# A change to a kernel

A Trainium2 kernel in raw Bass for eight cores. Each change is traced through the code before it is run; then its result is given, and at the end why.

## The inputs

From the reference program:

~~~python
kernel_name = 'mk_seq_preln_d1_jaxref_2048_8db6a9'
def setup_inputs(seed: int = 0):
    np.random.seed(seed)
    _w = jnp.asarray
    def _L0_attn_setup():
        import jax, jax.numpy as jnp
        import numpy as np
        HIDDEN = 2048
        NUM_HEADS = 16
        NUM_KV_HEADS = 16
        QK_NOPE = 128
        QK_ROPE = 64
        HEAD_DIM = QK_NOPE + QK_ROPE
        V_HEAD = 128
        KV_LORA = 512
        Q_LORA = 1536
        EPS = 1e-06
        def rmsnorm(x, w):
            var = jnp.mean(x * x, axis=-1, keepdims=True)
            return x * jax.lax.rsqrt(var + EPS) * w
        key = jax.random.key(seed)
        ks = jax.random.split(key, 8)
        s = lambda fan_in: 1.0 / np.sqrt(fan_in)
        return {'hidden_states': jax.random.normal(ks[0], (2, 2048, HIDDEN), jnp.float32), 'q_a_w': jax.random.normal(ks[1], (HIDDEN, Q_LORA), jnp.float32) * s(HIDDEN), 'q_a_ln_w': jnp.ones((Q_LORA,), jnp.float32), 'q_b_w': jax.random.normal(ks[2], (Q_LORA, NUM_HEADS * HEAD_DIM), jnp.float32) * s(Q_LORA), 'kv_a_w': jax.random.normal(ks[3], (HIDDEN, KV_LORA + NUM_KV_HEADS * QK_ROPE), jnp.float32) * s(HIDDEN), 'kv_a_ln_w': jnp.ones((KV_LORA,), jnp.float32), 'kv_b_w': jax.random.normal(ks[4], (KV_LORA, NUM_KV_HEADS * (QK_NOPE + V_HEAD)), jnp.float32) * s(KV_LORA), 'o_w': jax.random.normal(ks[5], (NUM_HEADS * V_HEAD, HIDDEN), jnp.float32) * s(NUM_HEADS * V_HEAD)}
    _L0_attn_in = _L0_attn_setup()
    def _L0_ffn_setup():
        import jax, jax.numpy as jnp
        import numpy as np
        TOPK = 2
        key = jax.random.key(seed)
        ks = jax.random.split(key, 6)
        B, T, H, S, r, ad = (2, 4096, 2048, 32, 16, 32)
        h = jax.random.normal(ks[0], (B, T, H), dtype=jnp.float32)
        Wr = jax.random.normal(ks[1], (S, H), dtype=jnp.float32) * 0.02
        U = jax.random.normal(ks[2], (S, H, r), dtype=jnp.float32) * 0.02
        V = jax.random.normal(ks[3], (S, r, H), dtype=jnp.float32) * 0.02
        attr = jax.random.normal(ks[4], (S, ad), dtype=jnp.float32) * 0.02
        Wa = jax.random.normal(ks[5], (1, ad), dtype=jnp.float32) * 0.02
        return {'h': h, 'Wr': Wr, 'U': U, 'V': V, 'attr': attr, 'Wa': Wa}
    _L0_ffn_in = _L0_ffn_setup()
    _d = {
        "L0_attn_hidden_states": _L0_attn_in["hidden_states"],
        "L0_attn_q_a_w": _L0_attn_in["q_a_w"],
        "L0_attn_q_a_ln_w": _L0_attn_in["q_a_ln_w"],
        "L0_attn_q_b_w": _L0_attn_in["q_b_w"],
        "L0_attn_kv_a_w": _L0_attn_in["kv_a_w"],
        "L0_attn_kv_a_ln_w": _L0_attn_in["kv_a_ln_w"],
        "L0_attn_kv_b_w": _L0_attn_in["kv_b_w"],
        "L0_attn_o_w": _L0_attn_in["o_w"],
        "L0_ffn_Wr": _L0_ffn_in["Wr"],
        "L0_ffn_U": _L0_ffn_in["U"],
        "L0_ffn_V": _L0_ffn_in["V"],
        "L0_ffn_attr": _L0_ffn_in["attr"],
        "L0_ffn_Wa": _L0_ffn_in["Wa"],
    }
    _x0 = _d["L0_attn_hidden_states"]
    _d["L0_attn_hidden_states"] = jax.random.normal(jax.random.fold_in(jax.random.key(seed), 1), (8, 2048, 2048), dtype=_x0.dtype)
    del _x0
    return _d
~~~

## The kernel

This version passes the check below. Parts that the changes do not touch are left out, as marked.

~~~python
import math
import contextlib
import numpy as np
import ml_dtypes
import concourse.bass as bass
import concourse.mybir as mybir
from concourse.bass_utils import run_bass_kernel_spmd
F32 = mybir.dt.float32
BF16 = mybir.dt.bfloat16
AX = mybir.AxisListType.X
ALU = mybir.AluOpType
ACT = mybir.ActivationFunctionType
T = 2048
D = 2048
NH = 16
DN = 128
DR = 64
DV = 128
QL = 1536
KL = 512
NE = 32
RK = 16
NTC = T // 128
SCALE = float(np.float32(1.0) / np.sqrt(np.float32(DN + DR)))
O_ID = 0
# ... lines 26 to 52 stand in the diff
P_VA = 50176
P_WR = 88576
P_AT = 25600
P_H2 = 66560
P_H2T = 68608
P_Z = 72704
P_ZT = 73728
# ... lines 60 to 70 stand in the diff
F_MX = 4560
F_T4 = 4562
# ... lines 73 to 76 left out
F_NB = 4575
F_RZ = 4577
NF = 4592
NX = 5
NA = 4
# ... lines 82 to 91 stand in the diff
        "at_st1", "at_st2", "o_pe", "x2_ev", "at_in0",
        "at_in1", "at_in2", "at_in3", "xr_in0", "xr_in1", "xr_in2", "xr_in3",
        "xr_in4", "out_st0", "out_st1", "out_st2", "out_st3", "out_st4",
# ... lines 95 to 102 stand in the diff
        return big.rearrange("p (f t) -> p f t", t=stride)[:, :, 0:w]
    pad = stride - w
    big = arena[:, base - pad: base - pad + n * stride]
    return big.rearrange("p (f t) -> p f t", t=stride)[:, :, pad:stride]
# ... lines 107 to 110 left out
def proj_groups(h):
    pair = (h + 1) // 2
    qr = [("qr", pair, t) for t in ((0, 1) if h % 2 else (2, 3))] if pair < NH // 2 else []
    if h == 0:
        qr = [("qr", 0, t) for t in range(4)]
    kn = [("kn", h, t) for t in range(4)]
    qn = [("qn", h, t) for t in range(4)]
    v = [("v", h, t) for t in range(4)]
    nk, nq = [("nk", h, 0)], [("nq", h, 0)]
    order = kn + qn[:1] + nk + qn[1:] + qr + v[:1] + nq + v[1:]
# ... lines 121 to 128 left out
def fill_table(h):
# ... lines 130 to 138 left out
    done = spent = 0
    at = 0
    for n in range(LAST_FILL + 1):
        spent += own[n]
        goal = total * (n + 1) / (LAST_FILL + 1)
        while todo and (spent + done < goal or n == LAST_FILL):
            num, kind, whose, part, size, ns = todo[0]
# ... lines 146 to 155 left out
NQ_STEP = [next(n for n in range(NS) for p in FILL[h][n] if p[1] == "nq" and p[5] == p[6])
           if h + 1 < NH else None for h in range(NH)]
def ow_at(k):
    return A_OW + 2048 * k if k < 12 else 33792 + 2048 * (k - 12)
# ... lines 160 to 167 stand in the diff
    ow = nc.dram_tensor("ow", [NH * DV, D], F32, kind="ExternalInput").ap()
    wrt = nc.dram_tensor("wrt", [128, 16 * NE], F32, kind="ExternalInput").ap()
    ua = nc.dram_tensor("ua", [128, 16 * NE * RK], F32, kind="ExternalInput").ap()
    va = nc.dram_tensor("va", [128, 4 * D], F32, kind="ExternalInput").ap()
# ... lines 172 to 176 left out
    kr_spill = nc.dram_tensor("kr_spill", [NH * DR, T], BF16, kind="Internal").ap()
    attn_spill = nc.dram_tensor("attn_spill", [T, NH * DV], BF16, kind="Internal").ap()
# ... lines 179 to 182 left out
    with contextlib.ExitStack() as es:
        AB = es.enter_context(nc.sbuf_tensor("AB", [128, NB], BF16))
        AF = es.enter_context(nc.sbuf_tensor("AF", [128, NF], F32))
        PS = es.enter_context(nc.psum_tensor("PS", [128, 4096], F32))
        S = {n: es.enter_context(nc.semaphore(n)) for n in SEMS}
        def B(off, w, p0=0, p1=128):
            return AB[p0:p1, off:off + w]
        def F(off, w, p0=0, p1=128):
            return AF[p0:p1, off:off + w]
        def PB(b, o=0, w=512, p0=0, p1=128):
# ... lines 193 to 198 stand in the diff
            return XRING[c % NX][:, 512 * g:512 * g + 512]
        def PBH(b, o=0, w=1024):
            return PS[:, 512 * b:512 * b + 512].bitcast(BF16)[:, o:o + w]
        def ST(i):
            return AF[:, F_ST + i: F_ST + i + 1]
# ... lines 204 to 207 left out
        def sync_program(e):
            e.dma_start(B(O_ID, 128), ident_h).then_inc(S["const"], 16)
            e.dma_start(B(O_KEEP, 128), keep_h).then_inc(S["const"], 16)
# ... lines 211 to 229 stand in the diff
                    sync_load_kr(e, h + 1)
                for qg in range(4):
                    n = 4 * h + qg
                    e.wait_ge(S["at_ev"], n + 1)
                    dst = attn_spill[512 * qg:512 * qg + 512, 128 * h:128 * (h + 1)].rearrange(
# ... lines 235 to 237 left out
            for b in range(NAT):
                e.wait_ge(S[f"at_st{b}"], 16 * len(range(b, 4 * NH, NAT)))
# ... lines 240 to 254 left out
                        sync_load_x(e, c + NX)
            for b in range(NX):
# ... lines 257 to 262 stand in the diff
            dst = B(P_AT + 2048 * (c % NA), 2048).rearrange("p (f t) -> p f t", t=128)
            e.dma_start_transpose(dst, attn_spill[128 * c:128 * (c + 1), :]).then_inc(
                S[f"at_in{c % NA}"], 16)
        def sync_load_x(e, c):
            e.dma_start(XRING[c % NX], x[128 * c:128 * (c + 1), :]).then_inc(
                S[f"xr_in{c % NX}"], 16)
# ... lines 269 to 283 stand in the diff
                    S["wow"], 16)
            for h in range(NH):
                if h + 2 < NH:
                    e.wait_ge(S["pj_pe"], G_BASE[h + 1])
                    pool_load_head(e, h + 2)
                if h == NH - 1:
                    e.wait_ge(S["pj_pe"], G_BASE[NH])
                    for k in range(12, 16):
                        e.dma_start(B(ow_at(k), 2048), ow[128 * k:128 * (k + 1), :]).then_inc(
                            S["wow"], 16)
                    e.dma_start(B(P_WR, 512), wrt).then_inc(S["wffn"], 16)
                    for k in range(2):
                        e.dma_start(B(P_UA + 4096 * k, 4096),
                                    ua[:, 4096 * k:4096 * (k + 1)]).then_inc(S["wffn"], 16)
                    for k in range(2):
                        e.dma_start(B(P_VA + 4096 * k, 4096),
                                    va[:, 4096 * k:4096 * (k + 1)]).then_inc(S["wffn"], 16)
                for n, (qg, j, r) in enumerate(STEPS):
                    if j >= 4 * qg:
                        st = NS * h + n
                        e.wait_ge(S["exp_act"], st + 1)
# ... lines 305 to 368 stand in the diff
            for h in range(NH):
                for n in range(NS):
                    st = NS * h + n
                    if st + 1 < NS * NH:
# ... lines 373 to 378 left out
            e.wait_ge(S["wow"], 256)
            e.wait_ge(S["at_ev"], 4 * NH)
            for i in range(NTC + 3):
                pe_out_step(e, i)
        def pe_out_step(e, i):
            if i < NTC:
                e.wait_ge(S[f"at_in{i % NA}"], 16 * (i // NA + 1))
            if i == 1:
                e.wait_ge(S["wffn"], 16 * 5)
# ... lines 388 to 440 left out
        def pe_proj(e, num, kind, whose, part, first, end, size):
            bank = 6 + num % 2
            b = whose % 2
            if first == 0:
                if num >= 2:
                    e.wait_ge(S["pj_ev"], num - 1)
                if kind in ("kn", "v"):
                    e.wait_ge(S[f"wkv{b}"], 16 * (whose // 2 + 1))
                elif kind == "qn":
                    e.wait_ge(S[f"wq{b}"], 16 * (whose // 2 + 1))
                elif kind == "qr":
                    e.wait_ge(S[f"wr{b}"], 16 * (whose // 2 + 1))
                else:
# ... lines 454 to 470 stand in the diff
                else:
                    rope, t = divmod(k, 4)
                    ones = O_ONE + 32 * (1 + b) if rope and kind == "nq" else O_ONE
                    m = e.matmul(PB(bank, 0, 512, 32 * t, 32 * t + 32), B(ones, 32),
# ... lines 475 to 478 left out
        def pe_scores(e, st):
# ... lines 480 to 482 left out
            if n == 0:
                e.wait_ge(S["pj_ev"], place(h, "nq") + 1)
# ... lines 485 to 490 left out
            e.matmul(PB(st % 2, o, w), B(A_KR + 2048 * b + 128 * j, 128),
                     B(A_QR + 2048 * ((h // 2) % 2) + q0, w), start=False, stop=True,
                     skip_group_check=True).then_inc(S["s_pe"], 1)
        def pe_pv(e, st):
# ... lines 495 to 498 left out
            if n == 0:
                e.wait_ge(S["pj_ev"], G_BASE[h + 1])
# ... lines 501 to 504 left out
            order = [*range(r + 1, 4), r] if masked else range(4)
            opened = set()
            for i in order:
                if masked and i == r:
                    e.wait_ge(S["mask_rdy"], 16 * h + j + 1)
                m = e.matmul(PB(2 + 2 * (gen % 2) + i // 2, 129 * (i % 2), 129),
                             B(p + 128 * i, 128), B(A_V + 2112 * (h % 2) + 132 * j, 129),
                             start=(j == 0 and i // 2 not in opened), stop=False,
# ... lines 513 to 589 stand in the diff
            for h in range(NH):
                for n in range(NS):
                    st = NS * h + n
                    for num, kind, whose, part, _, end, size in FILL[h][n]:
                        if end == size:
                            dve_proj(e, num, kind, whose, part)
# ... lines 596 to 598 left out
                        dve_gen(e, st - 1)
# ... lines 600 to 605 stand in the diff
                    if g == 0:
                        e.wait_ge(S[f"xr_in{i % NX}"], 16 * (i // NX + 1))
                    e.wait_ge(S["o_pe"], 4 * i + g + 1)
                    e.tensor_add(XR(i, g), PB((4 * i + g) % 3), XR(i, g)).then_inc(S["x2_ev"], 1)
                if i >= 3:
                    c = i - 3
                    e.wait_ge(S["out_pe"], 4 * c + g + 1)
                    e.scalar_tensor_tensor(XR(c, g), PB(3), ST(S_F0 + c % 3), XR(c, g),
                                           ALU.mult, ALU.add).then_inc(S["out_ev"], 1)
                if i < NTC:
                    e.drain()
                    e.bn_stats(F(F_BN + 6 * g, 6), XR(i, g))
            if i < NTC:
                e.drain()
                e.bn_aggr(F(F_ST + S_MEAN, 2), F(F_BN, 24))
                e.drain()
                e.tensor_scalar(ST(S_VARR), ST(S_VAR), 1e-5, None, ALU.add).then_inc(
# ... lines 623 to 628 left out
            if 1 <= i <= NTC:
# ... lines 630 to 646 left out
                e.scalar_tensor_tensor(ga, em, 1.0, F(F_AWB, 32), ALU.mult, ALU.mult,
                                       accum_out=ST(S_GA))
                if c >= 2:
                    e.wait_ge(S["zt_pe"], c - 1)
                e.drain()
# ... lines 652 to 654 left out
                e.tensor_tensor(z, hu, em.unsqueeze(2).to_broadcast([128, NE, RK]),
                                ALU.mult).then_inc(S["z_rdy"], 1)
        def dve_proj(e, num, kind, whose, part):
            bank = 6 + num % 2
            b = whose % 2
            e.wait_ge(S["pj_pe"], num + 1)
            if kind in ("nk", "nq"):
                e.tensor_reduce(F(F_MX + (kind == "nk"), 1), PB(bank), AX, ALU.max).then_inc(
# ... lines 663 to 666 left out
            if kind == "v":
# ... lines 668 to 674 stand in the diff
                    if h >= 1:
                        e.wait_ge(S["pj_pe"], place(h - 1, "nq") + 1)
                    dve_squares(e, A_KN + 2048 * (h % 2), A_KR + 2048 * (h % 2))
# ... lines 678 to 680 left out
        def dve_squares(e, nope, rope):
            e.drain()
            e.tensor_tensor(B(A_SQ, 2048), B(nope, 2048), B(nope, 2048), ALU.mult)
            e.tensor_tensor(B(A_SQ + 2048, 2048), B(rope, 2048), B(rope, 2048),
                            ALU.mult).then_inc(S["sq_rdy"], 1)
        def dve_bound(e):
            e.drain()
            for q in range(4):
                e.tensor_copy(F(F_T4 + 2 * q, 2, 0, 32), F(F_MX, 2, 32 * q, 32 * q + 32))
            e.drain()
            e.tensor_reduce(F(F_M2, 2, 0, 32),
                            F(F_T4, 8, 0, 32).rearrange("p (g c) -> p c g", c=2), AX, ALU.max)
            e.drain()
            e.tensor_tensor(F(F_PR, 1, 0, 32), F(F_M2, 1, 0, 32), F(F_M2 + 1, 1, 0, 32),
                            ALU.mult).then_inc(S["bp_rdy"], 1)
# ... lines 696 to 701 left out
        def dve_gen(e, st):
# ... lines 703 to 712 left out
            e.drain()
            e.tensor_tensor(
                B(A_AT + 512 * (gen % NAT), 512).rearrange("p (b i v) -> p b i v", b=2, v=128),
# ... lines 716 to 746 stand in the diff
                for n, (qg, j, r) in enumerate(STEPS):
# ... lines 748 to 752 left out
                    e.activation(B(A_P + 512 * (st % NP) + o, w), PB(st % 2, o, w), ACT.Exp,
                                 bias=F(F_NB + h % 2, 1), scale=SCALE).then_inc(S["exp_act"], 1)
# ... lines 755 to 758 left out
        def act_bound(e, h):
            e.wait_ge(S["bp_rdy"], h + 1)
            e.activation(F(F_LR, 1, 0, 32), F(F_PR, 1, 0, 32), ACT.Ln, bias=0.0,
                         scale=1.0).then_inc(S["bl_act"], 1)
            e.wait_ge(S["bl_act"], h + 1)
            e.activation(F(F_RT2, 1, 0, 32), F(F_LR, 1, 0, 32), ACT.Exp, bias=0.0,
                         scale=0.5).then_inc(S["bs_act"], 1)
        def act_out_step(e, i):
# ... lines 767 to 788 left out
            if 1 <= i <= NTC:
                e.wait_ge(S["m8_rdy"], i)
                e.activation(F(F_ESB, 32), PB(7, 0, NE), ACT.Exp, bias=ST(S_NEGM1), scale=1.0,
                             accum_out=ST(S_ZR)).then_inc(S["re_act"], 1)
# ... lines 793 to 809 left out
def rows_in(w):
    k = w.shape[0] // 128
# ... lines 812 to 819 stand in the diff
        2, 1, 0, 3)).reshape(NH // 2, 128, QL)
    kvb = np.asarray(inputs["L0_attn_kv_b_w"], dtype=f32).reshape(4, 128, NH, 2, 128)
    kvb = np.ascontiguousarray(kvb.transpose(2, 1, 3, 0, 4)).reshape(NH, 128, 1024)
    ow = np.ascontiguousarray(inputs["L0_attn_o_w"], dtype=f32)
    wrt = rows_in(np.asarray(inputs["L0_ffn_Wr"], dtype=f32).T)
    ua = rows_in(np.asarray(inputs["L0_ffn_U"], dtype=f32).transpose(1, 0, 2).reshape(D, NE * RK))
    va = rows_in(np.asarray(inputs["L0_ffn_V"], dtype=f32).reshape(NE * RK, D))
    attrt = np.ascontiguousarray(np.asarray(inputs["L0_ffn_attr"], dtype=f32).T)
# ... lines 828 to 834 stand in the diff
    x = np.ascontiguousarray(np.asarray(inputs["L0_attn_hidden_states"], dtype=np.float32))
# ... lines 836 to 843 left out
~~~

## The check

Each version is built for the chip and then run in the instruction-level simulator with its race detector on. The run must end, and the outputs must be finite and agree with the reference within bounds. A version can fail by a data race, a semaphore race, a deadlock, NaN or inf, wrong values, a read of memory that it has not written, or a refusal by the build. The simulator fills memory that was never written with NaN and refuses most reads of bytes that still belong to an earlier tile. The race detector takes semaphore waits and drains, with what follows from them, as order. Queue order serves between TensorE's matmuls and transposes, except in the row-tile case below; on another engine it does not order a compute instruction's write after an earlier compute instruction's read, whatever the distance. It also counts as data races, when nothing orders them, two engines on one PSUM bank and 32-partition quadrant, reads included; two matmuls from different row tiles of one tiling mode into one bank and quadrant; and two Pool instructions in which different Q7 cores both read or both write the same 16 partitions, the cores being counted from each operand's start partition. A wait on an engine's compute instruction covers its earlier compute instructions. Most reads of SBUF or PSUM bytes last written under another tensor's name are refused, padding included.

## Change 1, to the kernel above

~~~diff
--- before.py
+++ after.py
@@ -26,27 +26,30 @@
 O_ATTRB = 656
 O_WAB = 128
 O_ONE = 576
+O_ONEF = 256
 O_KEEP = 864
 O_LN1 = 1024
 O_QLAT = 33792
-O_WBIG = 58368
-O_LN1T = 82944
-O_QLT = 84992
-O_TRB = 86528
 O_KVLAT = 88576
 NB = 96768
 A_OW = 1024
-A_WQ = 25600
-A_WR = 28672
-A_WKV = 31744
+A_W0 = 66560
+A_W1 = 25600
+A_SQ = 29696
 A_QN = 58368
 A_QR = 62464
-A_KN = 66560
-A_V = 70656
-A_KR = 74880
-A_SQ = 78976
+A_KN = 70656
+A_V = 74752
+A_KR = 78976
 A_P = 83072
 A_AT = 86144
+L_W = 58368
+L_X = 64512
+L_H = 72704
+L_KR = 72704
+L_SQ = 76800
+L_QACC = 80896
+L_KVACC = 84992
 NP = 6
 NAT = 3
 P_UA = 41984
@@ -60,11 +63,13 @@
 F_QLN = 128
 F_KVLN = 140
 F_ST = 144
+F_EPS = F_ST + 47
 F_ESB = F_ST + 48
 F_MASKF = F_ST + 80
 F_SC2 = F_ST + 112
 F_XB = 304
 F_X2S = 2352
+F_RQ = 2352
 F_BN = 4400
 F_RT = 4432
 F_AWB = 4528
@@ -82,10 +87,11 @@
 (S_SSUM, S_M, S_S2, S_VARR, S_RSTD, S_MX, S_NEGMS, S_Z, S_LNZ, S_B2,
  S_MEAN, S_VAR, S_NEGM1, S_ZR, S_S2G, S_DEN, S_REC, S_GA, S_F0, S_F1, S_F2,
  S_SB, S_SC, S_T0, S_T1) = range(25)
-SEMS = ("const", "small", "wqa", "wkva", "wow", "wffn",
-        "aw_act", "x_in", "ln_var", "ln_log", "ln_rstd", "ln_out",
-        "rms_var", "rms_log", "rms_rstd", "rms_out", "tr_pe", "tr_ev",
-        "qraw_pe", "qraw_ev", "kv_pe", "kv_ev", "kr_st", "consts",
+SEMS = ("const", "small", "wow", "wffn",
+        "aw_act", "x_in0", "x_in1", "x_in2", "x_in3", "ln_var", "ln_log", "ln_rstd", "ln_out",
+        "one_rdy", "ax_pe", "ax_ev", "u_pe", "u_ev", "usq", "uacc", "slog", "srstd",
+        "wa0", "wa1", "wa2", "wa3", "wa4", "wa5", "wb0", "wb1", "wb2",
+        "kr_st0", "kr_st1", "kr_st2", "kr_st3",
         "wq0", "wq1", "wr0", "wr1", "wkv0", "wkv1", "kr_in0", "kr_in1",
         "set_rdy", "pj_pe", "pj_ev", "sq_rdy", "bp_rdy", "bl_act", "bs_act",
         "bias_rdy", "s_pe", "exp_act", "mask_rdy", "pv_pe", "at_ev", "at_st0",
@@ -95,8 +101,43 @@
         "l2_var", "l2_log", "l2_rstd", "h2_rdy", "t2_pe", "t2_ev", "hu_pe",
         "m8_rdy", "re_act", "z_rdy", "zt_pe", "zt_ev", "out_pe", "out_ev",
         "awb_pe")
-TR_B = 7 * NTC
-TR_E = TR_B + 3 * NTC
+NE1 = 6
+NKV = 4
+NQ0 = 4
+NKR = 16
+NBLK = 24
+NU = 6
+NSQ = 4
+def unit_order():
+    first = [(0, n) for n in range(4)] + [(1, n) for n in range(4)]
+    first += [(0, 4), (0, 5), (1, 4), (1, 5)]
+    first += [(g, n) for g in (2, 3) for n in range(NE1)]
+    return first + [(g, n) for n in range(NE1, NBLK) for g in range(4)]
+UNITS = unit_order()
+UNIT = {u: i for i, u in enumerate(UNITS)}
+def aux_order():
+    def t(*cs):
+        return [("t", c, half) for c in cs for half in range(2)]
+    order = t(0, 1, 2, 3, 4) + [("kv", 0, 0)] + t(5, 6, 7) + [("kv", 1, 0)]
+    order += t(8, 9, 10, 11) + [("kv", 2, 0)] + t(12, 13, 14, 15) + [("kv", 3, 0)]
+    return order + [("q", g, 0) for g in range(4)]
+AUX = {a: i for i, a in enumerate(aux_order())}
+SUMS = {a: i for i, a in enumerate(a for a in aux_order() if a[0] != "t")}
+SQUARED = [u for u in UNITS if u[1] < NKR]
+SQ_AT = {u: i for i, u in enumerate(SQUARED)}
+ADDED = {u: i for i, u in enumerate(u for u in SQUARED if u[1] not in (0, NQ0))}
+def weight_at(n):
+    return O_QLAT + 2048 * (6 + n) if n < NE1 else L_W + 2048 * ((n - NE1) % 3)
+def weight_sem(n):
+    return f"wa{n}" if n < NE1 else f"wb{(n - NE1) % 3}"
+def weight_count(n):
+    return 16 if n < NE1 else 16 * ((n - NE1) // 3 + 1)
+def a_wkv(b):
+    return A_W1 if b else A_W0
+def a_wq(b):
+    return a_wkv(b) + 1024
+def a_wr(b):
+    return a_wkv(b) + 2560
 def strided_cols(arena, base, n, stride, w, limit=NB):
     if base + n * stride <= limit:
         big = arena[:, base: base + n * stride]
@@ -160,8 +201,7 @@
 def build():
     nc = bass.Bass("TRN2", target_bir_lowering=False)
     x = nc.dram_tensor("x", [T, D], F32, kind="ExternalInput").ap()
-    qa = nc.dram_tensor("qa", [D, QL], F32, kind="ExternalInput").ap()
-    kva = nc.dram_tensor("kva", [D, QL], F32, kind="ExternalInput").ap()
+    wab = nc.dram_tensor("wab", [NBLK, 128, 2048], F32, kind="ExternalInput").ap()
     qbn = nc.dram_tensor("qbn", [NH, 128, QL], F32, kind="ExternalInput").ap()
     qbr = nc.dram_tensor("qbr", [NH // 2, 128, QL], F32, kind="ExternalInput").ap()
     kvb = nc.dram_tensor("kvb", [NH, 128, 1024], F32, kind="ExternalInput").ap()
@@ -193,6 +233,7 @@
             return PS[p0:p1, 512 * b + o: 512 * b + o + w]
         def BF(off, w):
             return AB[:, off:off + 2 * w].bitcast(F32)
+        XIN = (F(F_XB, 2048), F(F_X2S, 2048), BF(L_X, 2048), BF(L_X + 4096, 2048))
         XRING = (F(F_XB, 2048), F(F_X2S, 2048), BF(89088, 2048), BF(A_QN, 2048),
                  BF(A_QR, 2048))
         def XR(c, g):
@@ -211,19 +252,19 @@
             e.dma_start(F(F_QLN, 12), qln).then_inc(S["const"], 16)
             e.dma_start(F(F_KVLN, 4), kvln).then_inc(S["const"], 16)
             for c in range(NTC):
-                if c >= 1:
-                    e.wait_ge(S["ln_out"], c)
-                e.dma_start(F(F_XB, 2048), x[128 * c:128 * (c + 1), :]).then_inc(S["x_in"], 16)
-            for c in range(NTC):
-                e.wait_ge(S["tr_ev"], TR_B + 3 * c + 2)
-                src = B(O_LN1T, 1024).rearrange("p (f t) -> p f t", t=128)
-                dst = kr_spill[0:1024, 128 * c:128 * (c + 1)].rearrange(
-                    "(f p) t -> p f t", p=128)
-                e.dma_start(dst, src).then_inc(S["kr_st"], 16)
-            e.wait_ge(S["kr_st"], 16 * NTC)
-            e.wait_ge(S["set_rdy"], 1)
-            sync_load_kr(e, 0)
-            sync_load_kr(e, 1)
+                if c >= 4:
+                    e.wait_ge(S["ln_out"], c - 3)
+                e.dma_start(XIN[c % 4], x[128 * c:128 * (c + 1), :]).then_inc(
+                    S[f"x_in{c % 4}"], 16)
+            for p in range(NH // 2):
+                for g in range(4):
+                    e.wait_ge(S["u_ev"], UNIT[g, NKR + p] + 1)
+                    e.dma_start(kr_spill[128 * p:128 * (p + 1), 512 * g:512 * (g + 1)],
+                                B(L_KR + 512 * g, 512)).then_inc(S[f"kr_st{g}"], 16)
+                if p == 1:
+                    e.wait_ge(S["set_rdy"], 1)
+                    sync_load_kr(e, 0)
+                    sync_load_kr(e, 1)
             for h in range(NH):
                 if 1 <= h < NH - 1:
                     e.wait_ge(S["s_pe"], NS * h)
@@ -257,6 +298,9 @@
                 e.wait_ge(S[f"out_st{b}"], 16 * len(range(b, NTC, NX)))
         def sync_load_kr(e, h):
             b = h % 2
+            if b == 0:
+                for g in range(4):
+                    e.wait_ge(S[f"kr_st{g}"], 16 * (h // 2 + 1))
             e.dma_start(B(A_KR + 2048 * b, 2048, 64 * b, 64 * b + 64),
                         kr_spill[64 * h:64 * h + 64, :]).then_inc(S[f"kr_in{b}"], 16)
         def sync_load_at(e, c):
@@ -269,15 +313,29 @@
         def gpsimd_program(e):
             e.dma_start(B(O_ATTRB, NE, 0, NE), attrt).then_inc(S["small"], 16)
             e.dma_start(B(O_WAB, 128, 0, NE), wac).then_inc(S["small"], 16)
-            for k in range(16):
-                e.dma_start(B(O_WBIG + 1536 * k, 1536),
-                            qa[128 * k:128 * (k + 1), :]).then_inc(S["wqa"], 16)
-            e.wait_ge(S["qraw_pe"], NTC)
-            for k in range(16):
-                e.dma_start(B(O_WBIG + 1536 * k, 1536),
-                            kva[128 * k:128 * (k + 1), :]).then_inc(S["wkva"], 16)
-            e.wait_ge(S["kv_pe"], NTC)
+            for n in range(4):
+                pool_load_block(e, n)
+            for n in range(4, NE1):
+                if n == 4:
+                    e.wait_ge(S["x_in3"], 16)
+                pool_load_block(e, n)
+            e.memset(BF(O_ONEF, 128), 1.0).then_inc(S["one_rdy"], 1)
+            for n in range(1, 4):
+                pool_add(e, 0, n)
+            e.wait_ge(S["x_in3"], 32)
+            for n in range(NE1, NE1 + 3):
+                pool_load_block(e, n)
+            for g, n in UNITS[4:4 * NE1]:
+                if n not in (0, NQ0):
+                    pool_add(e, g, n)
+            for n in range(NE1, NKR):
+                for g in range(4):
+                    pool_add(e, g, n)
+                pool_load_block(e, n + 3)
+            for n in range(NKR, NBLK - 3):
+                pool_load_block(e, n + 3)
             pool_load_head(e, 0)
+            e.wait_ge(S["u_pe"], len(UNITS))
             pool_load_head(e, 1)
             for k in range(12):
                 e.dma_start(B(ow_at(k), 2048), ow[128 * k:128 * (k + 1), :]).then_inc(
@@ -305,64 +363,93 @@
                         dg = B(A_P + 512 * (st % NP) + 128 * r, 128)
                         e.tensor_tensor(dg, dg, B(O_KEEP, 128), ALU.mult).then_inc(
                             S["mask_rdy"], 1)
+        def pool_load_block(e, n):
+            if n >= NE1 + 3:
+                e.wait_ge(S["u_pe"], UNIT[3, n - 3] + 1)
+            e.dma_start(B(weight_at(n), 2048), wab[n]).then_inc(S[weight_sem(n)], 16)
+        def pool_add(e, g, n):
+            u = g, n
+            e.wait_ge(S["usq"], SQ_AT[u] + 1)
+            if ADDED[u] >= 1:
+                e.wait_ge(S["uacc"], ADDED[u])
+            acc = BF(L_KVACC + 1024 * (g % 2) if n < NQ0 else L_QACC + 1024 * g, 512)
+            e.tensor_tensor(acc, acc, BF(L_SQ + 1024 * (ADDED[u] % NSQ), 512), ALU.add).then_inc(
+                S["uacc"], 1)
         def pool_load_head(e, h):
             b = h % 2
-            e.dma_start(B(A_WKV + 1024 * b, 1024), kvb[h]).then_inc(S[f"wkv{b}"], 16)
-            e.dma_start(B(A_WQ + 1536 * b, 1536), qbn[h]).then_inc(S[f"wq{b}"], 16)
+            e.dma_start(B(a_wkv(b), 1024), kvb[h]).then_inc(S[f"wkv{b}"], 16)
+            e.dma_start(B(a_wq(b), 1536), qbn[h]).then_inc(S[f"wq{b}"], 16)
             for p in ((0,) if h == 0 else ((h + 1) // 2,) if h % 2 and h + 1 < NH else ()):
-                e.dma_start(B(A_WR + 1536 * (p % 2), 1536), qbr[p]).then_inc(
+                e.dma_start(B(a_wr(p % 2), 1536), qbr[p]).then_inc(
                     S[f"wr{p % 2}"], 16)
-        def pe_transposes(e, src_off, cnt, bank):
-            for i in range(cnt):
-                m = e.matmul(PB(bank, 128 * i, 128), B(src_off + 128 * i, 128), B(O_ID, 128),
-                             start=True, stop=True, skip_group_check=True)
-            m.then_inc(S["tr_pe"], 1)
-        def pe_lora(e, c, done):
+        def pe_ln_transposes(e, c):
+            e.wait_ge(S["ln_out"], c + 1)
+            for half in range(2):
+                a = AUX["t", c, half]
+                if a >= 2:
+                    e.wait_ge(S["ax_ev"], a - 1)
+                for k in range(8):
+                    m = e.transpose(PBH(a % 2, 128 * k, 128),
+                                    B(L_H + 2048 * (c % 2) + 1024 * half + 128 * k, 128),
+                                    B(O_ID, 128))
+                m.then_inc(S["ax_pe"], 1)
+        def pe_unit(e, g, n):
+            u = UNIT[g, n]
+            if n == 0:
+                e.wait_ge(S["ax_ev"], AUX["t", 4 * g + 3, 1] + 1)
+            if g == 0:
+                e.wait_ge(S[weight_sem(n)], weight_count(n))
+            if u >= NU:
+                e.wait_ge(S["u_ev"], u - NU + 1)
             for k in range(16):
-                for b in range(3):
-                    m = e.matmul(PB(b), B(O_LN1 + 2048 * k + 128 * c, 128),
-                                 B(O_WBIG + 1536 * k + 512 * b, 512),
-                                 start=(k == 0), stop=(k == 15), skip_group_check=True)
-            m.then_inc(done, 1)
+                m = e.matmul(PB(2 + u % NU), B(weight_at(n) + 128 * k, 128),
+                             B(O_LN1 + 2048 * k + 512 * g, 512),
+                             start=(k == 0), stop=(k == 15), skip_group_check=True)
+            m.then_inc(S["u_pe"], 1)
+        def pe_sum(e, kind, g):
+            a = AUX[kind, g, 0]
+            e.wait_ge(S["ax_ev"], a - 1)
+            e.wait_ge(S["uacc"], ADDED[g, NQ0 - 1 if kind == "kv" else NKR - 1] + 1)
+            acc = L_KVACC + 1024 * (g % 2) if kind == "kv" else L_QACC + 1024 * g
+            e.matmul(PB(a % 2), BF(O_ONEF, 128), BF(acc, 512), start=True, stop=True,
+                     skip_group_check=True).then_inc(S["ax_pe"], 1)
         def tensor_program(e):
             e.wait_ge(S["small"], 32)
             e.matmul(PB(7, 0, NE), B(O_WAB, 128, 0, NE), B(O_ATTRB, NE, 0, NE),
                      start=True, stop=True).then_inc(S["awb_pe"], 1)
             e.wait_ge(S["const"], 64)
             e.wait_ge(S["aw_act"], 1)
-            for c in range(NTC):
-                n = 7 * c
-                e.wait_ge(S["ln_out"], c + 1)
+            for c in range(4):
+                pe_ln_transposes(e, c)
+            for n in range(4):
+                pe_unit(e, 0, n)
+            pe_ln_transposes(e, 4)
+            e.wait_ge(S["one_rdy"], 1)
+            pe_sum(e, "kv", 0)
+            for c in range(5, 8):
+                pe_ln_transposes(e, c)
+            for n in range(4):
+                pe_unit(e, 1, n)
+            pe_unit(e, 0, 4)
+            pe_sum(e, "kv", 1)
+            pe_unit(e, 0, 5)
+            pe_unit(e, 1, 4)
+            pe_unit(e, 1, 5)
+            for g in (2, 3):
+                for c in range(4 * g, 4 * g + 4):
+                    pe_ln_transposes(e, c)
+                for n in range(5):
+                    pe_unit(e, g, n)
+                pe_sum(e, "kv", g)
+                pe_unit(e, g, 5)
+            for n in range(NE1, NBLK):
                 for g in range(4):
-                    if c >= 1 or g >= 2:
-                        e.wait_ge(S["tr_ev"], n if g == 0 else n + g - 1)
-                    pe_transposes(e, O_LN1T + 512 * g, 4, 3 if g % 2 == 0 else 7)
-                if c == 0:
-                    e.wait_ge(S["wqa"], 256)
-                e.wait_ge(S["tr_ev"], n + 4)
-                if c >= 1:
-                    e.wait_ge(S["qraw_ev"], c)
-                pe_lora(e, c, S["qraw_pe"])
-                e.wait_ge(S["rms_out"], c + 1)
-                for g in range(3):
-                    e.wait_ge(S["tr_ev"], n + 4 + g - 1)
-                    pe_transposes(e, O_QLT + 512 * g, 4, 3 if g % 2 == 0 else 7)
-            e.wait_ge(S["wkva"], 256)
-            e.wait_ge(S["qraw_ev"], NTC)
-            pe_lora(e, 0, S["kv_pe"])
-            for c in range(NTC):
-                n = TR_B + 3 * c
-                e.wait_ge(S["kv_ev"], c + 1)
-                if c + 1 < NTC:
-                    pe_lora(e, c + 1, S["kv_pe"])
-                e.wait_ge(S["tr_ev"], n)
-                pe_transposes(e, O_TRB, 4, 3)
-                pe_transposes(e, O_TRB + 512, 4, 7)
-                e.wait_ge(S["rms_out"], NTC + c + 1)
-                e.wait_ge(S["tr_ev"], n + 1)
-                pe_transposes(e, O_QLT, 4, 3)
+                    pe_unit(e, g, n)
+                if n == NKR:
+                    for g in range(4):
+                        pe_sum(e, "q", g)
             e.wait_ge(S["set_rdy"], 1)
-            e.wait_ge(S["tr_ev"], TR_E)
+            e.wait_ge(S["u_ev"], len(UNITS))
             for num, (kind, whose, part, size, _) in enumerate(GROUPS[0]):
                 pe_proj(e, num, kind, whose, part, 0, size, size)
             pe_scores(e, 0)
@@ -454,17 +541,17 @@
                     e.wait_ge(S["sq_rdy"], 2 * whose + (1 if kind == "nk" else 2))
             for k in range(first, end):
                 if kind == "kn":
-                    m = e.matmul(PB(bank), B(A_WKV + 1024 * b + 128 * k, 128),
+                    m = e.matmul(PB(bank), B(a_wkv(b) + 128 * k, 128),
                                  B(O_KVLAT + 2048 * k + 512 * part, 512),
                                  start=(k == 0), stop=(k == size - 1), skip_group_check=True)
                 elif kind == "v":
                     t, kk = divmod(k, 4)
                     m = e.matmul(PB(bank, 128 * t, 128),
                                  B(O_KVLAT + 2048 * kk + 128 * (4 * part + t), 128),
-                                 B(A_WKV + 1024 * b + 512 + 128 * kk, 128),
+                                 B(a_wkv(b) + 512 + 128 * kk, 128),
                                  start=(k == 0), stop=(k == size - 1), skip_group_check=True)
                 elif kind in ("qn", "qr"):
-                    w = (A_WQ if kind == "qn" else A_WR) + 1536 * b
+                    w = a_wq(b) if kind == "qn" else a_wr(b)
                     m = e.matmul(PB(bank), B(w + 128 * k, 128),
                                  B(O_QLAT + 2048 * k + 512 * part, 512),
                                  start=(k == 0), stop=(k == size - 1), skip_group_check=True)
@@ -513,77 +600,76 @@
                              skip_group_check=True)
                 opened.add(i // 2)
             m.then_inc(S["pv_pe"], 1)
-        def dve_ln(e, idx, src, dst):
-            e.reduce_sum(ST(S_SSUM), src, axis=AX)
+        def dve_ln_pair(e, c):
+            for i in (c, c + 1):
+                e.wait_ge(S[f"x_in{i % 4}"], 16 * (i // 4 + 1))
+                for g in range(4):
+                    e.bn_stats(F(F_BN + 6 * g, 6), XIN[i % 4][:, 512 * g:512 * g + 512])
+                e.drain()
+                e.bn_aggr(F(F_T4 + 2 * (i % 2), 2), F(F_BN, 24))
+                e.drain()
+                e.tensor_scalar(ST(S_F0 + i % 2), F(F_T4 + 2 * (i % 2) + 1, 1), 1e-5, None,
+                                ALU.add).then_inc(S["ln_var"], 1)
+            for i in (c, c + 1):
+                e.wait_ge(S["ln_rstd"], i + 1)
+                if i >= 2:
+                    e.wait_ge(S["ax_pe"], AUX["t", i - 2, 1] + 1)
+                e.tensor_scalar(B(L_H + 2048 * (i % 2), 2048), XIN[i % 4],
+                                F(F_T4 + 2 * (i % 2), 1), ST(S_T0 + i % 2),
+                                ALU.subtract, ALU.mult).then_inc(S["ln_out"], 1)
+        def dve_kv_out(e, g):
+            e.wait_ge(S["srstd"], SUMS["kv", g, 0] + 1)
+            for n in range(4):
+                e.scalar_tensor_tensor(B(O_KVLAT + 2048 * n + 512 * g, 512),
+                                       PB(2 + UNIT[g, n] % NU), F(F_KVLN + n, 1),
+                                       BF(L_KVACC + 1024 * (g % 2), 512),
+                                       ALU.mult, ALU.mult).then_inc(S["u_ev"], 1)
+        def dve_q_out(e, g, n):
+            u = UNIT[g, n]
+            e.wait_ge(S["u_pe"], u + 1)
+            e.wait_ge(S["usq"], SQ_AT[g, n] + 1)
+            e.tensor_scalar_mul(B(O_QLAT + 2048 * (n - NQ0) + 512 * g, 512), PB(2 + u % NU),
+                                F(F_QLN + n - NQ0, 1)).then_inc(S["u_ev"], 1)
+        def dve_kr_out(e, g, n):
+            u = UNIT[g, n]
+            e.wait_ge(S["u_pe"], u + 1)
+            if n > NKR:
+                e.wait_ge(S[f"kr_st{g}"], 16 * (n - NKR))
+            e.tensor_copy(B(L_KR + 512 * g, 512), PB(2 + u % NU)).then_inc(S["u_ev"], 1)
+        def vector_program(e):
+            e.memset(F(F_EPS, 1), 1e-6)
             e.drain()
-            e.tensor_scalar_mul(ST(S_M), ST(S_SSUM), 1.0 / D)
-            e.drain()
-            e.scalar_tensor_tensor(B(O_TRB, 2048), src, ST(S_M), src, ALU.subtract, ALU.mult,
-                                   accum_out=ST(S_S2))
-            e.drain()
-            e.tensor_scalar(ST(S_VARR), ST(S_S2), 1.0 / D, 1e-5, ALU.mult, ALU.add).then_inc(
-                S["ln_var"], 1)
-            e.wait_ge(S["ln_rstd"], idx + 1)
-            e.tensor_scalar(dst, src, ST(S_M), ST(S_RSTD), ALU.subtract, ALU.mult).then_inc(
-                S["ln_out"], 1)
-        def dve_rms(e, idx, src, n, dst):
-            e.drain()
-            e.scalar_tensor_tensor(B(O_TRB, n), src, 1.0, src, ALU.mult, ALU.mult,
-                                   accum_out=ST(S_SB))
-            e.drain()
-            e.tensor_scalar(ST(S_SC), ST(S_SB), 1.0 / n, 1e-6, ALU.mult, ALU.add).then_inc(
-                S["rms_var"], 1)
-            e.wait_ge(S["rms_rstd"], idx + 1)
-            e.tensor_scalar_mul(dst, src, ST(S_LNZ)).then_inc(S["rms_out"], 1)
-        def dve_tr_out(e, n, dst, bank, cnt):
-            e.wait_ge(S["tr_pe"], n + 1)
-            e.tensor_copy(dst, PB(bank, 0, 128 * cnt)).then_inc(S["tr_ev"], 1)
-        def dve_tr_scaled(e, n, dst, bank, w):
-            e.wait_ge(S["tr_pe"], n + 1)
-            for i in range(4):
-                m = e.tensor_scalar_mul(B(dst + 2048 * i, 128), PB(bank, 128 * i, 128),
-                                        F(w + i, 1))
-            m.then_inc(S["tr_ev"], 1)
-        def vector_program(e):
             e.wait_ge(S["const"], 64)
-            e.wait_ge(S["x_in"], 16)
-            dve_ln(e, 0, F(F_XB, 2048), B(O_LN1T, 2048))
-            for c in range(NTC):
+            dve_ln_pair(e, 0)
+            dve_ln_pair(e, 2)
+            dve_ln_pair(e, 4)
+            dve_kv_out(e, 0)
+            dve_ln_pair(e, 6)
+            dve_ln_pair(e, 8)
+            dve_kv_out(e, 1)
+            dve_q_out(e, 0, 4)
+            dve_q_out(e, 0, 5)
+            dve_ln_pair(e, 10)
+            dve_q_out(e, 1, 4)
+            dve_q_out(e, 1, 5)
+            dve_ln_pair(e, 12)
+            dve_kv_out(e, 2)
+            dve_q_out(e, 2, 4)
+            dve_ln_pair(e, 14)
+            dve_q_out(e, 2, 5)
+            dve_kv_out(e, 3)
+            dve_q_out(e, 3, 4)
+            dve_q_out(e, 3, 5)
+            for n in range(NE1, NKR):
                 for g in range(4):
-                    dve_tr_out(e, 7 * c + g,
-                               strided_cols(AB, O_LN1 + 8192 * g + 128 * c, 4, 2048, 128),
-                               3 if g % 2 == 0 else 7, 4)
-                if c + 1 < NTC:
-                    e.wait_ge(S["x_in"], 16 * (c + 2))
-                    dve_ln(e, c + 1, F(F_XB, 2048), B(O_LN1T, 2048))
-                e.wait_ge(S["qraw_pe"], c + 1)
-                e.tensor_copy(F(F_X2S, QL), PS[:, 0:QL]).then_inc(S["qraw_ev"], 1)
-                dve_rms(e, c, F(F_X2S, QL), QL, B(O_QLT, QL))
-                for g in range(3):
-                    dve_tr_scaled(e, 7 * c + 4 + g, O_QLAT + 8192 * g + 128 * c,
-                                  3 if g % 2 == 0 else 7, F_QLN + 4 * g)
-            for c in range(NTC):
-                n = TR_B + 3 * c
-                e.wait_ge(S["kv_pe"], c + 1)
-                e.tensor_copy(B(O_TRB, 512), PB(1))
-                e.tensor_copy(B(O_TRB + 512, 512), PB(2))
-                e.tensor_copy(F(F_X2S, KL), PB(0)).then_inc(S["kv_ev"], 1)
-                if c >= 1:
-                    e.wait_ge(S["kr_st"], 16 * c)
-                dve_tr_out(e, n, B(O_LN1T, 512), 3, 4)
-                dve_tr_out(e, n + 1, B(O_LN1T + 512, 512), 7, 4)
-                dve_rms(e, NTC + c, F(F_X2S, KL), KL, B(O_QLT, 512))
-                dve_tr_scaled(e, n + 2, O_KVLAT + 128 * c, 3, F_KVLN)
-            e.memset(B(O_ONE, 32), 1.0)
-            e.memset(B(O_ONE + 32, 64), 0.0)
-            e.drain()
-            e.memset(B(O_ONE + 32, 32, 0, 64), 1.0)
-            e.memset(B(O_ONE + 64, 32, 64, 128), 1.0)
-            e.memset(B(A_KR, 2048, 64, 128), 0.0)
-            e.memset(B(A_KR + 2048, 2048, 0, 64), 0.0)
-            e.memset(strided_cols(AB, A_V + 128, 16, 132, 1), 1.0)
-            e.memset(strided_cols(AB, A_V + 2112 + 128, 16, 132, 1), 1.0).then_inc(
-                S["set_rdy"], 1)
+                    dve_q_out(e, g, n)
+            for g in range(4):
+                dve_kr_out(e, g, NKR)
+            e.wait_ge(S["srstd"], 8)
+            dve_settings(e)
+            for n in range(NKR + 1, NBLK):
+                for g in range(4):
+                    dve_kr_out(e, g, n)
             for num, (kind, whose, part, _, _) in enumerate(GROUPS[0]):
                 dve_proj(e, num, kind, whose, part)
             dve_bias(e, 0)
@@ -600,6 +686,17 @@
             dve_gen(e, NS * NH - 1)
             for i in range(NTC + 3):
                 dve_out_step(e, i)
+        def dve_settings(e):
+            e.memset(B(O_ONE, 32), 1.0)
+            e.memset(B(O_ONE + 32, 64), 0.0)
+            e.drain()
+            e.memset(B(O_ONE + 32, 32, 0, 64), 1.0)
+            e.memset(B(O_ONE + 64, 32, 64, 128), 1.0)
+            e.memset(B(A_KR, 2048, 64, 128), 0.0)
+            e.memset(B(A_KR + 2048, 2048, 0, 64), 0.0)
+            e.memset(strided_cols(AB, A_V + 128, 16, 132, 1), 1.0)
+            e.memset(strided_cols(AB, A_V + 2112 + 128, 16, 132, 1), 1.0).then_inc(
+                S["set_rdy"], 1)
         def dve_out_step(e, i):
             for g in range(4):
                 if i < NTC:
@@ -668,7 +765,11 @@
                 dst = strided_cols(AB, A_V + 2112 * b + 528 * part, 4, 132, 128)
             else:
                 dst = B({"kn": A_KN, "qn": A_QN, "qr": A_QR}[kind] + 2048 * b + 512 * part, 512)
-            e.tensor_copy(dst, PB(bank)).then_inc(S["pj_ev"], 1)
+            if kind in ("qn", "qr"):
+                m = e.tensor_tensor(dst, PB(bank), F(F_RQ + 512 * part, 512), ALU.mult)
+            else:
+                m = e.tensor_copy(dst, PB(bank))
+            m.then_inc(S["pj_ev"], 1)
             for h in range(NH):
                 if num == place(h, "kn"):
                     e.wait_ge(S[f"kr_in{h % 2}"], 16 * (h // 2 + 1))
@@ -716,31 +817,101 @@
                 PV(gen)[:, :, :, 0:128],
                 F(F_RZ + 4 * (gen % 2), 4).rearrange("p (b i s) -> p b i s", b=2, s=1).to_broadcast(
                     [128, 2, 2, 128]), ALU.mult).then_inc(S["at_ev"], 1)
-        def act_ln(e, idx):
-            e.wait_ge(S["ln_var"], idx + 1)
-            e.activation(ST(S_T0), ST(S_VARR), ACT.Ln, bias=0.0, scale=1.0).then_inc(
-                S["ln_log"], 1)
-            e.wait_ge(S["ln_log"], idx + 1)
-            e.activation(ST(S_RSTD), ST(S_T0), ACT.Exp, bias=0.0, scale=-0.5).then_inc(
-                S["ln_rstd"], 1)
-        def act_rms(e, idx):
-            e.wait_ge(S["rms_var"], idx + 1)
-            e.activation(ST(S_T1), ST(S_SC), ACT.Ln, bias=0.0, scale=1.0).then_inc(
-                S["rms_log"], 1)
-            e.wait_ge(S["rms_log"], idx + 1)
-            e.activation(ST(S_LNZ), ST(S_T1), ACT.Exp, bias=0.0, scale=-0.5).then_inc(
-                S["rms_rstd"], 1)
+        def act_ln(e, c):
+            e.wait_ge(S["ln_var"], c + 1)
+            e.activation(ST(S_T0 + c % 2), ST(S_F0 + c % 2), ACT.Ln, bias=0.0,
+                         scale=1.0).then_inc(S["ln_log"], 1)
+            e.wait_ge(S["ln_log"], c + 1)
+            e.activation(ST(S_T0 + c % 2), ST(S_T0 + c % 2), ACT.Exp, bias=0.0,
+                         scale=-0.5).then_inc(S["ln_rstd"], 1)
+        def act_ln_out(e, c):
+            for half in range(2):
+                a = AUX["t", c, half]
+                e.wait_ge(S["ax_pe"], a + 1)
+                e.activation(strided_cols(AB, O_LN1 + 16384 * half + 128 * c, 8, 2048, 128),
+                             PBH(a % 2).rearrange("p (f t) -> p f t", t=128),
+                             ACT.Copy).then_inc(S["ax_ev"], 1)
+        def act_square(e, g, n):
+            u = UNIT[g, n]
+            e.wait_ge(S["u_pe"], u + 1)
+            if n == 0:
+                if g >= 2:
+                    e.wait_ge(S["u_ev"], UNIT[g - 2, 3] + 1)
+                dst = BF(L_KVACC + 1024 * (g % 2), 512)
+            elif n == NQ0:
+                dst = BF(L_QACC + 1024 * g, 512)
+            else:
+                i = ADDED[g, n]
+                if i >= NSQ:
+                    e.wait_ge(S["uacc"], i - NSQ + 1)
+                dst = BF(L_SQ + 1024 * (i % NSQ), 512)
+            e.activation(dst, PB(2 + u % NU), ACT.Square).then_inc(S["usq"], 1)
+        def act_scale(e, kind, g):
+            a, i = AUX[kind, g, 0], SUMS[kind, g, 0]
+            e.wait_ge(S["ax_pe"], a + 1)
+            dst = BF(L_KVACC + 1024 * (g % 2), 512) if kind == "kv" else F(F_RQ + 512 * g, 512)
+            e.activation(dst, PB(a % 2), ACT.Ln, bias=F(F_EPS, 1),
+                         scale=1.0 / (KL if kind == "kv" else QL)).then_inc(S["ax_ev"], 1)
+            e.wait_ge(S["ax_ev"], a + 1)
+            e.activation(dst, dst, ACT.Exp, bias=0.0, scale=-0.5).then_inc(
+                S["srstd"], 1)
         def scalar_program(e):
             e.wait_ge(S["awb_pe"], 1)
             e.activation(F(F_AWB, NE), PB(7, 0, NE), ACT.Sigmoid, bias=0.0,
                          scale=1.0).then_inc(S["aw_act"], 1)
-            act_ln(e, 0)
-            for c in range(NTC):
-                if c + 1 < NTC:
-                    act_ln(e, c + 1)
-                act_rms(e, c)
-            for c in range(NTC):
-                act_rms(e, NTC + c)
+            for c in range(2):
+                act_ln(e, c)
+            for c in range(2):
+                act_ln_out(e, c)
+            for c in range(2, 4):
+                act_ln(e, c)
+            for c in range(2, 4):
+                act_ln_out(e, c)
+            for n in range(4):
+                act_square(e, 0, n)
+            for c in range(4, 6):
+                act_ln(e, c)
+            act_ln_out(e, 4)
+            act_scale(e, "kv", 0)
+            act_ln_out(e, 5)
+            for c in range(6, 8):
+                act_ln(e, c)
+            for c in range(6, 8):
+                act_ln_out(e, c)
+            for c in range(8, 10):
+                act_ln(e, c)
+            for n in range(4):
+                act_square(e, 1, n)
+            act_square(e, 0, 4)
+            act_scale(e, "kv", 1)
+            act_square(e, 0, 5)
+            for c in range(10, 12):
+                act_ln(e, c)
+            act_square(e, 1, 4)
+            act_square(e, 1, 5)
+            for c in range(8, 10):
+                act_ln_out(e, c)
+            for c in range(10, 12):
+                act_ln_out(e, c)
+            for c in range(12, 14):
+                act_ln(e, c)
+            for n in range(5):
+                act_square(e, 2, n)
+            act_scale(e, "kv", 2)
+            for c in range(14, 16):
+                act_ln(e, c)
+            act_square(e, 2, 5)
+            for c in range(12, 16):
+                act_ln_out(e, c)
+            for n in range(5):
+                act_square(e, 3, n)
+            act_scale(e, "kv", 3)
+            act_square(e, 3, 5)
+            for n in range(NE1, NKR):
+                for g in range(4):
+                    act_square(e, g, n)
+            for g in range(4):
+                act_scale(e, "q", g)
             act_bound(e, 0)
             for h in range(NH):
                 e.wait_ge(S["bias_rdy"], h + 1)
@@ -812,8 +983,11 @@
     return np.ascontiguousarray(w.reshape(k, 128, -1).transpose(1, 0, 2)).reshape(128, -1)
 def prep_inputs(inputs):
     f32 = np.float32
-    qa = np.ascontiguousarray(inputs["L0_attn_q_a_w"], dtype=f32)
-    kva = np.ascontiguousarray(inputs["L0_attn_kv_a_w"], dtype=f32)
+    qa = np.asarray(inputs["L0_attn_q_a_w"], dtype=f32)
+    kva = np.asarray(inputs["L0_attn_kv_a_w"], dtype=f32)
+    wab = np.concatenate([kva[:, :KL], qa, kva[:, KL:]], axis=1)
+    wab = np.ascontiguousarray(wab.reshape(16, 128, NBLK, 128).transpose(2, 1, 0, 3)).reshape(
+        NBLK, 128, 2048)
     qb = np.asarray(inputs["L0_attn_q_b_w"], dtype=f32).reshape(12, 128, NH, DN + DR)
     qbn = np.ascontiguousarray(qb[..., :DN].transpose(2, 1, 0, 3)).reshape(NH, 128, QL)
     qbr = np.ascontiguousarray(qb[..., DN:].reshape(12, 128, NH // 2, 2 * DR).transpose(
@@ -828,7 +1002,7 @@
     wac = np.ascontiguousarray(np.asarray(inputs["L0_ffn_Wa"], dtype=f32)[0][:, None].repeat(128, 1))
     qln = np.ascontiguousarray(np.asarray(inputs["L0_attn_q_a_ln_w"], dtype=f32).reshape(12, 128).T)
     kvln = np.ascontiguousarray(np.asarray(inputs["L0_attn_kv_a_ln_w"], dtype=f32).reshape(4, 128).T)
-    return dict(qa=qa, kva=kva, qbn=qbn, qbr=qbr, kvb=kvb, ow=ow, wrt=wrt,
+    return dict(wab=wab, qbn=qbn, qbr=qbr, kvb=kvb, ow=ow, wrt=wrt,
                 ua=ua, va=va, attrt=attrt, wac=wac, qln=qln, kvln=kvln)
 def kernel(**inputs):
     shared = prep_inputs(inputs)
~~~

### Trace

1. The hunks in order.
 - Constants: the A_ map moves (A_W0 66560, A_W1 25600, A_SQ 29696, A_KN 70656, A_V 74752, A_KR 78976), L_ regions appear, and F_EPS, F_RQ and O_ONEF are new.
 - Semaphores: the x_in, wa/wb, kr_st, u_, ax_ and s-series replace the old ones.
 - Tables: UNITS, AUX, SUMS, SQUARED, ADDED.
 - Inputs: wab replaces qa and kva.
 - Sync: four x buffers, and kr stores per (p, g).
 - Pool: block loads, adds of squares, head loads.
 - PE: transposes to banks 0 and 1, units to banks 2 to 7, ones-matmul sums.
 - DVE: paired LN, scaled evictions, settings; qn and qr are multiplied by F_RQ.
 - ACT: LN, transposed copies, squares, scales.
 - Host: wab packing.

2. Column map. O_LN1 covers 1024..33792, O_QLAT 33792..58368, O_KVLAT 88576..96768. Early blocks wa0..5 sit at 33792+2048·(6..11) = 46080..58368, the QLAT rows of latents 6..11. L_W holds 58368..64512. L_X holds 64512..72704 as two fp32 buffers, L_H 72704..76800, L_SQ 76800..80896, L_QACC 80896..84992, L_KVACC 84992..87040. L_KR (72704..74752) reuses L_H. O_ONEF takes 256..512 beside O_WAB 128..256, O_ONE 576..672 and O_ATTRB 656..688.

3. Does O_ONE+96 = 672 overwrite O_ATTRB? The matmul reading it precedes awb_pe, then aw_act and everything later; set_rdy is far behind. Ordered.

4. x loads. c=4 waits ln_out ≥ 1, so x0 has been read; c=15 waits 12. x2 and x3 land in L_X, with last chunks 14 and 15. dve_ln_pair(c) waits x_in[i%4] at 16·(i//4+1), at most one DMA in flight per semaphore. F_BN reuse: bn_stats of the second chunk overwrites F_BN after bn_aggr of the first, and a drain lies between. F_T4 at index i%2: the next pair's bn_aggr overwrites the mean read by the previous pair's tensor_scalar; drains precede it. The ST(S_F0+i%2) write against ACT's read is covered because ln_rstd was awaited. S_T0 is rewritten by ACT's act_ln(c+2) while DVE reads it for c: ln_var c+3 is incremented after a drain that follows those reads. Closed.

5. LN pair slots: L_H slot i%2 is rewritten after ax_pe ≥ AUX["t",i−2,1]+1. Does PE reach that? pe_ln_transposes(c) waits ax_ev ≥ a−1, incremented by ACT in AUX order: t0..t4, kv0, t5..t7, kv1, t8..t11, kv2, t12..t15, kv3, q0..3. Indices: t0..t4 take 0..9, kv0 10, t5..t7 11..16, kv1 17, t8..t11 18..25, kv2 26, t12..t15 27..34, kv3 35, q 36..39. PE's order is t0–3, four units, t4, kv0, t5–7, units, kv1, then t8..11, kv2, t12..15, kv3: matching. Banks alternate as a%2. The ACT order matches too: ..., kv1, t8, t9, t10, t11, kv2, t12..t15, kv3.

6. UNITS: (0,0..3)=0..3, (1,0..3)=4..7, (0,4)=8, (0,5)=9, (1,4)=10, (1,5)=11, (2,0..5)=12..17, (3,0..5)=18..23, then n-major from 24. PE issues (1,0–3), (0,4), kv1, (0,5), (1,4), (1,5), as listed. DVE's u_ev order: kv_out 0 (0–3), kv_out 1 (4–7), 8, 9, 10, 11, kv_out 2 (12–15), 16, 17, kv_out 3 (18–21), 22, 23, then n-major. In order, single incrementer.

7. Deadlock through bank reuse: unit 6 waits u_ev ≥ 1, from kv_out(0), which waits srstd ≥ 1. That needs ax_pe 11 (kv0), issued before (1,0). kv0 needs uacc ≥ ADDED[0,3]+1 = 3, from Pool. ADDED skips n = 0 and 4: (0,1..3)=0..2, (1,1..3)=3..5, (0,5)=6, (1,5)=7, (2,1..3)=8..10, (2,5)=11, (3,1..3)=12..14, (3,5)=15. Pool's first three adds precede `e.wait_ge(S["x_in3"], 32)`. That needs x7, which needs ln_out ≥ 4: pairs 0 and 2. Reachable. x_in3 reaching 32 means x7 has landed, not that L_W is freed; L_W 58368..64512 does not touch L_X, so it is only pacing.

8. DVE order around kv_out(0): dve_ln_pair(4) needs ax_pe for t2 and t3, done before units. ACT: squares (0,0..3), act_ln 4, 5, out 4, scale kv0, out 5. PE t5 needs ln_out 6 (from pair 4) and ax_ev ≥ 10, so kv0 is unaffected. DVE pair 6 waits ln_rstd 7 and 8 and ax_pe t4, t5; ACT reaches act_ln 6 after out 5. PE t6 follows t5. Pair 8: ln_var 9 and 10; act_ln 8, 9 follow out 7, and t6/t7 need ln_out 8, already given. Good.

9. Middle: ACT squares group 1, needing u_pe 8, where units 6 and 7 need u_ev 1 and 2 from kv_out(0), before pair 6. act_square(0,4) needs u_pe 9: unit 8 waits u_ev ≥ 3. Scale kv1 needs uacc 6. PE's kv1 waits ax_ev ≥ 16, done. DVE after pair 8: kv_out 1, q_out(0,4) waits u_pe 9 and usq 9, q_out(0,5), pair 10 waits act_ln 10 and 11, reached by ACT after square(0,5). Pair 10's normalisation waits ax_pe of t8 and t9. PE gets there after (1,5): unit 11 needs u_ev 6, met. t9 waits ax_ev ≥ 19 (a=20), meaning t8's first half evicted by ACT: act_ln_out 8 follows act_square(1,4) and (1,5), which need u_pe 12. Fine. t10 needs ln_out 11 from pair 10. ACT act_ln_out(10, 11) then act_ln 12, 13.

10. Later: DVE q_out(1,4), (1,5), pair 12 (ln_var 13, 14; then ax_pe t10, t11). PE t11, then units 12..16, unit 16 needs u_ev 11, met; kv2. Act squares (2,0..4), scale kv2 needs uacc through (2,3), ADDED 10, so uacc 11. Pool's list UNITS[4:24] runs (1,1..3), (0,5), (1,5), (2,1..3), all squared. square(2,0) waits u_ev ≥ UNIT[0,3]+1 = 4, met. DVE kv_out 2, q_out(2,4), pair 14: ACT act_ln 14, 15 after scale kv2. PE unit 17 (2,5) waits u_ev 12. t12..13 need ln_out 14; t14 needs pair 14, whose normalisation needs ax_pe t13. ACT square(2,5) precedes out 12; PE issues (2,5) before t12. t13 second half waits ax_ev a−1, from out 12 and 13. Closed. Group 3: units 18..22; unit 22 waits u_ev 17 (q_out(2,4)), 23 waits 18. kv3 is issued before (3,5). Closed.

11. Do q evictions overwrite wa blocks? q latent row n−4: n=10..15 write rows 6..11, which hold wa0..5. dve_q_out(g,10) waits u_pe of unit (g,10), after all early units on PE. Closed. KVLAT lies above L_KVACC. XIN[1] = F_X2S 2352..4400 is F_RQ; the q scales are written after the last x13 read: x13's ln_out preceded its transposes on the chain. Closed.

12. SQ ring: square i≥4 waits uacc ≥ i−3, the adds that read that slot. First-add reads of acc: Pool waits usq, covering n=0. QACC for n=4: usq of (g,5) follows (g,4). L_KVACC group 2 square waits u_ev 4, covering kv_out(0) reads and the PE sum. Pool's chain waits uacc ≥ ADDED[u], all previous adds.

13. wb loads: n≥9 waits u_pe of (3,n−3), in PE order. Pool loop n=6..15 adds n before loading n+3; load 9 waits unit (3,6), which needs block 6 only. The last loads are 23. Unit (g,n) reads weight count 16·((n−6)//3+1): exact.

14. L_KR against L_H: dve_kr_out(g,16) overwrites L_H, whose last transposes precede u_pe. The kr store p waits u_ev UNIT[g,16+p]+1, and the next write waits kr_st 16·(n−16). sync at p=1 waits set_rdy: dve_settings precedes n=17 and waits srstd 8. q sums follow n=16 on PE; they need uacc 60 in total, from ACT squares through n=15. Units n=17 need u_ev through unit 66, from kr_out 16. No cycle: u_ev for n=16 comes first.

15. Settings regions: A_KR 78976..83072 covers L_SQ tail and L_QACC 80896..83072; srstd 8 follows all q sums. A_V 74752..78976 lies over L_H tail and L_SQ; Pool reads ended before the sums. The ones column memset at A_V is clear of L_KR. kr loads write A_KR after set_rdy.

16. Head 0 weights: a_wkv(0)=66560..70656 over L_X (64512..72704). pool_load_head(0) runs after Pool's waits on u_pe for (3,20), so x14 and x15 are long read. Head 1 goes to A_W1 25600..29696 in LN1 rows 12 and 13, after u_pe 96. `ow_at(k)` loads k<12 cover 1024..25600, after the same wait. A_SQ 29696..33792 is written by DVE after kr_out waits cover all units. a_wr(b) adds 2560, ending at 4096: exact. P_AT = 25600 and P_UA come after projections.

17. A_QN 58368..62464 and A_QR 62464..66560 overlay L_W: PE units are done (u_pe awaited by DVE). A_KN 70656..74752 overlaps L_KR 72704..74752, whose last store (p=7) is read by DMA. dve_proj "kn" parts write A_KN + 2048·b + 512·part. Head 0 (b=0) covers 70656..72704; head 1 (b=1) covers 72704..74752. Before head 1's kn writes, DVE waits for `kr_in` at head 0's kn group, count 16 only: this orders p=0 stores, not p=7. Is there a later wait? sync_load_kr(h=2) waits kr_st ≥ 32, after all stores on sync's queue were issued. Head 1's kn projections run in head 0's FILL, with nothing printed waiting kr_st ≥ 128. DVE's last kr_st wait is n=23: 16·7 = 112, the p=6 store. The p=7 stores read L_KR unfenced against the head 1 kn evictions.

18. Does another edge cover p=7? The at_ev, at_st path does: at_st DMAs complete separately. A wait on a DMA's semaphore covers that DMA alone, as the Trainium skill's DMA page says completion is not FIFO per issuing engine. kr_in1's first load was issued at p=1, so it precedes p=7. sync_load_kr(2) needs s_pe ≥ NS, later than head 1's kn writes, which occur within head 0's steps. Hence no completion edge reaches DVE.

19. Other places: F_EPS is F_ST+47, outside the 25 ST names; its ACT read follows ln_var increments after a drain. fp32 Square operands, bf16 transposes into PBH and the fp32 ones matmul are legal. The bias `F_T4` reuse follows drains.

20. Forecast: the value flow and wait cycles close everywhere traced. The one open pair is the p=7 kr_spill store reading L_KR at 72704..74752 and DVE's head 1 kn eviction into the same bytes, with no semaphore between them. The detector follows waits, not elapsed time, so a data race is the expected first failure.

Verdict before the run: it fails with a data race (chance of passing: 22 in 100).

### Result

The version failed with a data race.

~~~text
RaceCondition: Single-core race (core 0)
WRITE(AB) without proper synchronization with prior op READ(AB) that updates kr_st0 to 128, but this WRITE only waited on kr_st0 >= 112. The prior op is SDMA packets on HWDGE queue of SP (qSPDynamicHW) engines 0,1,2,3,4,5,6,7,8,9,10,11,12,13,14,15 (#50 on engine 0).
Prior Instruction I-142 :  SP DMACopy out=[dt.bfloat16@kr_spill_set+1835008:[[2048, 128], [1, 512]]] in=[dt.bfloat16@AB_set+72704:[[96768, 128], [1, 512]]] queue=qSPDynamicHW mode=Copy oob_is_err=True cce_op=AluOpType.bypass single_packet=False ant_dge_precooked=True  update:S[kr_st0]+=16
Current Instruction I-14400 : DVE TensorCopy out=[dt.bfloat16@AB_set+72704:[[96768, 128], [1, 512]]] in=[dt.float32@PS_set+3072:[[4096, 128], [1, 512]]]  update:S[pj_ev]++1
~~~

## Trying a fix

Step 17 found it. I-142 is the p=7, g=0 store (1835008 = 2048·896, row 128·7) reading 72704; I-14400 is head 1's first kn eviction there. DVE holds only kr_st0 ≥ 112. All four quarters need a wait for 128.

~~~diff
--- before.py
+++ after.py
@@ -671,4 +671,6 @@
                 for g in range(4):
                     dve_kr_out(e, g, n)
+            for g in range(4):
+                e.wait_ge(S[f"kr_st{g}"], 16 * (NH // 2))
             for num, (kind, whose, part, _, _) in enumerate(GROUPS[0]):
                 dve_proj(e, num, kind, whose, part)
~~~

Eight stores per quarter add 16 each, so 128 means that every read of L_KR is finished before any projection is evicted. The last stores need only u_ev counts that DVE has already given, and set_rdy came earlier, so no wait cycle appears. The remaining risk is a later fault hidden by this one, likely in the output phase, where F_RQ and the moved A_ regions share columns with buffers whose loads stand partly in left-out lines. Chance of passing: 85 in 100.

The patched version passed the check.

The run confirms that waiting for 128 on all four `kr_st` semaphores removes the race and closes no wait cycle; the patched version was not run on a chip. The patch cures the fault but adds more order than needed. Head 0's kn evictions, in 70656..72704, miss `L_KR` and now wait too, which gives up their overlap with the last stores. The sentence "All four quarters need a wait for 128" asks for too much: within one ring a later packet's write, the semaphore's included, comes after an earlier packet's read. The last four stores have one shape and go out on one queue, and the message shows the first on all 16 engines, so the full count of the last, on `kr_st3`, covers the reads of the other three. That form was not run.

## Why change 1 failed

The rule is the Trainium skill's DMA page: only the full completion count shows that a DMA is done. A reuse wait placed before each next staging write leaves the last store without one. Before the change the stores read `O_LN1T` at 82944, clear of the old `A_KN`, and SP awaited `16 * NTC` before loading KR, which DVE awaits. Nothing orders the pair on a chip either; whether bytes are lost there is not run.

The trace in hindsight. The forecast was right, and steps 17 and 18 decided it.

Step 10, "from out 12 and 13", is false: the second half of t13 is a=30 and waits `ax_ev` 29, which t12's evictions (27, 28) meet together with what precedes them. Step 14, "uacc 60", is false: 64 squared units less 8 first ones give 56. Step 14, "through unit 66", is false: unit (3,17) is 71 and waits for 66 counts, so through unit 65. Step 18, "The at_ev, at_st path does", is false as written and contradicts the step's own end: `at_ev` is DVE's own count. Step 18, "covers that DMA alone", is also false: a later DMA's full count covers an earlier DMA's reads in the rings that both use. An `at_st` count still comes too late here: `A_AT` has three slots, so a wait for reuse is first due at the fourth group of head 0, after head 1's first kn eviction; this rests partly on left-out lines of `fill_table` and `dve_gen`. No conclusion changes.

That head 1's kn evictions fall in head 0's FILL rested partly on left-out `fill_table` lines. The message and the patched version's pass agree with it.

To carry over. When a new memory map lays later data over a DMA staging buffer, check the last store out of it: per-iteration reuse waits stop one store short, so where SP stores and a compute engine is the first later writer, as here, that writer needs that store's full count, or a wait that is ordered after its reads.
